# A change to a kernel

A Trainium2 kernel in raw Bass. Each change is traced through the code before it is run; then its result is given, and at the end why.

## The inputs

The reference program's inputs, by name, type and shape:

~~~text
x: float32 [64, 256, 257, 2]
L0_tok_sqrt_eig: float32 [1, 256, 257]
L0_tok_pct: float32 [257, 256, 256]
L0_attn_K: float32 [512, 512]
L0_attn_temperature: float32 [1]
L0_attn_bias: float32 [1]
L0_ffn_W: float32 [7, 160, 160]
L0_ffn_b: float32 [7, 160]
~~~

## The kernel

This version passes the check below. Parts that the changes do not touch are left out, as marked.

~~~python
from contextlib import ExitStack
import numpy as np
import concourse.bass as bass
from concourse import mybir
F32 = mybir.dt.float32
F32R = mybir.dt.float32r
U32 = mybir.dt.uint32
ACT = mybir.ActivationFunctionType
ALU = mybir.AluOpType
AX_X = mybir.AxisListType.X
P = 128
NB, NLAT, MMAX, NLON = 64, 256, 257, 512
TILES = NLAT // P
CH = NLON // P
EPS = 1e-5
GM = 8
GROUPS = (MMAX - 1) // GM
RING1 = 4
ROW = 40
OUT_LO, OUT_W = 128, 32
FAR = 1048576.0
HALF = NLON // 2
Q = NLON // 4
RE_EVEN, IM_EVEN, RE_ODD, IM_ODD = (0, Q + 1), (Q + 1, 2 * Q), (2 * Q, 3 * Q), (3 * Q, 4 * Q)
DFT_COLS = IM_ODD[1]
MID = 5
WCOLS = 2 * P
TJ = 8
MAGIC = 12582912.0
def wait(eng, sem, value):
    if isinstance(value, int) and value <= 0:
        return
    eng.wait_ge(sem, value)
class OnChip:
    def __init__(self, nc, ctx):
        def sb(name, shape, dt=F32):
            return ctx.enter_context(nc.sbuf_tensor(name, shape, dt))
        self.dft = sb("dft", [P, DFT_COLS])
        self.Khi = sb("Khi", [P, CH, NLON], F32R)
        self.Klo = sb("Klo", [P, CH, NLON], F32R)
# ... lines 41 to 45 left out
        self.bias = sb("bias", [P, 1])
        self.rows = sb("rows", [P, TILES])
        self.Whi = sb("Whi", [P, MID, WCOLS], F32R)
        self.Wlo = sb("Wlo", [P, MID, WCOLS], F32R)
        self.W5 = sb("W5", [P, MID, P + 32])
        self.W1 = sb("W1", [64, 4, P], F32R)
        self.W7 = sb("W7", [P, P + 32])
        self.fb = sb("fb", [P, 13])
        self.sel = sb("sel", [64, 2])
        self.iota = sb("iota", [P, 16])
        self.count_i = sb("count_i", [P, 1], U32)
        self.dc = sb("dc", [NB, NLAT])
def stage1_spectrum(nc, const, xs_in, pct_in, se_in, K_in, W1_in, Wm_in, others, spec, recs):
    with ExitStack() as ctx:
        def sb(name, shape, dt=F32):
            return ctx.enter_context(nc.sbuf_tensor(name, shape, dt))
        def sem(name):
            return ctx.enter_context(nc.semaphore(name))
        xg = sb("xg", [P, RING1, GM * 2, P])
        pg = sb("pg", [P, RING1, GM * 2, NLAT])
        cg = sb("cg", [P, 2, GM * 2, P])
        se = sb("se", [P, MMAX * 2])
        stage = sb("stage", [P, 2, GM, NLAT])
        rec0 = sb("rec0", [P, 8, ROW])
        Kf = sb("Kf", [P, CH, NLON])
        Wf = sb("Wf", [P, MID, WCOLS])
        W1f = sb("W1f", [64, 4, P])
        W1h = sb("W1h", [64, 4, P], F32R)
        bank = [ctx.enter_context(nc.psum_tensor(f"s1b{i}", [P, 2, NLAT], F32)) for i in range(8)]
        se_loaded = sem("se_loaded")
        loaded = [sem(f"s1_loaded{i}") for i in range(RING1)]
        scaled = sem("s1_scaled")
        summed = sem("s1_summed")
        copied = sem("s1_copied")
        stored = [sem(f"s1_stored{i}") for i in range(2)]
        const_loaded = sem("const_loaded")
        const_hi = sem("const_hi")
        const_lo = sem("const_lo")
        rec_filled = sem("rec_filled")
        rec_stored = sem("rec_stored")
        block = ctx.enter_context(nc.Block())
        @block.sync
        def _(sp):
            def load(g, b):
                sp.dma_start(xg[:, b], xs_in[:, bass.ds(g * GM * 2, GM * 2), :]).then_inc(loaded[b], 16)
                sp.dma_start(pg[:, b], pct_in[:, bass.ds(g * GM * 2, GM * 2), :]).then_inc(loaded[b], 16)
            sp.dma_start(se[:, :], se_in).then_inc(se_loaded, 16)
            for b in range(RING1):
                load(b, b)
                if b == 1:
                    for dst, src in ((Kf[:, :, :], K_in), (Wf[:, :, :], Wm_in), (W1f[:, :, :], W1_in), *others):
                        sp.dma_start(dst, src).then_inc(const_loaded, 16)
            with nc.sync.Fori(RING1, GROUPS - RING1 + 1, RING1) as g0:
                for b in range(RING1):
                    sp.wait_ge(summed, g0 + (b - RING1 + 1))
                    load(g0 + b, b)
            sp.wait_ge(summed, GROUPS - RING1 + 1)
            sp.dma_start(xg[:, 0, 0:2], xs_in[:, GROUPS * GM * 2:, :]).then_inc(loaded[0], 16)
            sp.dma_start(pg[:, 0, 0:2], pct_in[:, GROUPS * GM * 2:, :]).then_inc(loaded[0], 16)
        @block.vector
        def _(dve):
            def scale(g, b):
                wait(dve, summed, g - 1)
                nc.vector.tensor_tensor(
                    cg[:, b % 2], xg[:, b], se_view(g), ALU.mult).then_inc(scaled, 1)
            def se_view(g):
                v = se[:, bass.ds(g * GM * 2, GM * 2)]
                return v.unsqueeze(2).to_broadcast([P, GM * 2, P])
            def split_weights():
                dve.wait_ge(const_loaded, 16 * (3 + len(others)))
                dve.wait_ge(const_hi, 3)
                for lo, full, hi in ((const.Klo, Kf, const.Khi), (const.Wlo, Wf, const.Whi), (W1f, W1f, W1h)):
                    nc.vector.tensor_tensor(lo[:, :, :], full[:, :, :], hi[:, :, :].bitcast(F32),
                                            ALU.subtract).then_inc(const_lo, 1)
                dve.wait_ge(const_lo, 3)
                nc.vector.tensor_scalar(W1f[:, :, :], W1f[:, :, :], const.sel[:, 1:2], None, ALU.mult).then_inc(const_lo, 1)
                dve.wait_ge(const_lo, 4)
                nc.vector.scalar_tensor_tensor(
                    out=const.W1[:, :, :].rearrange("p a b -> p (a b)"),
                    in0=W1h[:, :, :].bitcast(F32).rearrange("p a b -> p (a b)"), scalar=const.sel[:, 0:1],
                    in1=W1f[:, :, :].rearrange("p a b -> p (a b)"), op0=ALU.mult, op1=ALU.add).then_inc(const_lo, 1)
            nc.vector.memset(rec0[:, :, 1:ROW], 0.0).then_inc(rec_filled, 1)
            nc.vector.memset(rec0[:, :, 0:1], FAR).then_inc(rec_filled, 1)
            dve.wait_ge(se_loaded, 16)
            for b in range(RING1):
                dve.wait_ge(loaded[b], 32)
                scale(b, b)
                if b == 1:
                    split_weights()
            dve.wait_ge(const_lo, 5)
            with nc.vector.Fori(RING1, GROUPS - RING1 + 1, RING1) as g0:
                for b in range(RING1):
                    dve.wait_ge(loaded[b], g0 * (32 // RING1) + 32)
                    scale(g0 + b, b)
            dve.wait_ge(loaded[0], 32 * (GROUPS // RING1 + 1))
            dve.wait_ge(summed, GROUPS - 1)
            nc.vector.tensor_tensor(
                cg[:, 0, 0:2], xg[:, 0, 0:2],
                se[:, GROUPS * GM * 2:].unsqueeze(2).to_broadcast([P, 2, P]), ALU.mult).then_inc(scaled, 1)
        @block.tensor
        def _(pe):
            def multiply(g, b):
                pe.wait_ge(scaled, g + 1)
                wait(pe, copied, (g - 1) * 4)
                for m in range(GM):
                    for h in range(2):
                        last = nc.tensor.matmul(bank[(b % 2) * 4 + m // 2][:, m % 2, :],
                                                cg[:, b % 2, m * 2 + h, :], pg[:, b, m * 2 + h, :],
                                                start=(h == 0), stop=(h == 1))
                last.then_inc(summed, 1)
            for b in range(RING1):
                multiply(b, b)
            with nc.tensor.Fori(RING1, GROUPS - RING1 + 1, RING1) as g0:
                for b in range(RING1):
                    multiply(g0 + b, b)
            pe.wait_ge(scaled, GROUPS + 1)
            pe.wait_ge(copied, (GROUPS - 1) * 4)
            for h in range(2):
                last = nc.tensor.matmul(bank[0][:, 0, :], cg[:, 0, h, :], pg[:, 0, h, :],
                                        start=(h == 0), stop=(h == 1))
            last.then_inc(summed, 1)
        @block.scalar
        def _(act):
            def copy_out(g, b):
                act.wait_ge(summed, g + 1)
                if isinstance(g, int):
                    wait(act, stored[b % 2], 32 * (g // 2))
                else:
                    act.wait_ge(stored[b % 2], g * 16 - 16 * (b % 2))
                if isinstance(g, int) and g == 0:
                    nc.scalar.copy(const.dc[:, :], bank[0][0:NB, 0, :])
                for j in range(4):
                    nc.scalar.copy(stage[:, b % 2, 2 * j:2 * j + 2, :],
                                   bank[(b % 2) * 4 + j][:, :, :]).then_inc(copied, 1)
                act.wait_ge(copied, g * 4 + 4)
                for c in range(2):
                    act.dma_start(spec[:, bass.ds(g * GM + c * NLAT, GM), :],
                                  stage[c * NB:(c + 1) * NB, b % 2]).then_inc(stored[b % 2], 16)
            for b in range(RING1):
                copy_out(b, b)
                if b == 0:
                    act.wait_ge(const_loaded, 16 * (3 + len(others)))
                    for hi, full in ((const.Khi, Kf), (const.Whi, Wf), (W1h, W1f)):
                        nc.scalar.copy(hi[:, :, :], full[:, :, :]).then_inc(const_hi, 1)
            with nc.scalar.Fori(RING1, GROUPS - RING1 + 1, RING1) as g0:
                for b in range(RING1):
                    copy_out(g0 + b, b)
            act.wait_ge(summed, GROUPS + 1)
            act.wait_ge(stored[0], 32 * (GROUPS // 2))
            nc.scalar.copy(stage[:, 0, 0, :], bank[0][:, 0, :]).then_inc(copied, 1)
            act.wait_ge(copied, GROUPS * 4 + 1)
            act.dma_start(spec[:, 0, :], stage[0:NB, 0, 0, :]).then_inc(stored[0], 16)
            act.wait_ge(stored[0], 32 * (GROUPS // 2) + 16)
            act.wait_ge(stored[1], 32 * (GROUPS // 2))
        @block.gpsimd
        def _(pool):
            pool.wait_ge(rec_filled, 2)
            view = recs.rearrange("(p q r) w -> p q r w", p=P, r=8)
            for q in range(NB * NLAT // (P * 8)):
                pool.dma_start(view[:, q], rec0[:, :, :]).then_inc(rec_stored, 16)
            pool.wait_ge(rec_stored, 16 * (NB * NLAT // (P * 8)))
def stage2_blocks(nc, const, spec, recs, out):
    with ExitStack() as ctx:
        def sb(name, shape, dt=F32):
            return ctx.enter_context(nc.sbuf_tensor(name, shape, dt))
        def sem(name):
            return ctx.enter_context(nc.semaphore(name))
        dft, Khi, Klo, band, w16 = const.dft, const.Khi, const.Klo, const.band, const.w16
        tri, ident, temp, bias, rows = const.tri, const.ident, const.temp, const.bias, const.rows
# ... lines 215 to 260 left out
        ps_dft = [ctx.enter_context(nc.psum_tensor(f"ps_dft{i}", [P, NLON], F32)) for i in range(2)]
        ps_kx = [ctx.enter_context(nc.psum_tensor(f"ps_kx{i}", [P, NLON], F32)) for i in range(2)]
        ps_av = [ctx.enter_context(nc.psum_tensor(f"ps_av{i}", [P, NLON], F32)) for i in range(2)]
        ps_l = ctx.enter_context(nc.psum_tensor("ps_l", [P, TILES, NLAT], F32))
        ps_pT = ctx.enter_context(nc.psum_tensor("ps_pT", [P, TILES, NLAT], F32))
        consts_set = sem("consts_set")
        pe_dcT = sem("pe_dcT")
# ... lines 268 to 315 left out
        block = ctx.enter_context(nc.Block())
        FIRST, LAST = -2, NB + 2
        LOOP = (7, NB - 5)
        def settled(eng):
            eng.nop(nofuse=True)
        def slots(eng, slot):
            for i in range(FIRST, LOOP[0]):
                slot(i, i % 4, lambda n: 0 <= n < NB)
            with eng.Fori(LOOP[0], LOOP[1] - 3, 4) as i0:
                for u in range(4):
                    slot(i0 + u, (LOOP[0] + u) % 4, lambda n: True)
            for i in range(LOOP[1], LAST + 1):
                slot(i, i % 4, lambda n: 0 <= n < NB)
        @block.sync
        def _(sp):
            def load(n, k):
                sp.dma_start(xt[:, k].rearrange("p (h q) w -> p h (q w)", h=2),
                             spec[n].rearrange("(h p q) w -> p h (q w)", h=2, q=2)).then_inc(x_loaded[k], 16)
            for n in range(4):
                load(n, n)
            def slot(i, k, has):
                if has(i + 6):
                    sp.wait_ge(pe_dft, (i + 2) * 2 + 2)
                    load(i + 6, (k + 2) % 4)
                if has(i - 2):
                    sp.wait_ge(act_out, (i - 2) * 2 + 2)
                    sp.dma_start(out[i - 2].rearrange("(t p) w -> p t w", p=P),
                                 o[:, k % 2]).then_inc(out_stored[k % 2], 16)
            for i in range(FIRST, LOOP[0]):
                slot(i, i % 4, lambda n: 0 <= n < NB)
            with nc.sync.Fori(LOOP[0], LOOP[1] - 7, 4) as i0:
                for u in range(4):
                    slot(i0 + u, (LOOP[0] + u) % 4, lambda n: True)
            for i in range(LOOP[1] - 4, LAST + 1):
                slot(i, i % 4, lambda n: 0 <= n < NB)
            sp.wait_ge(out_stored[0], 16 * NB // 2)
            sp.wait_ge(out_stored[1], 16 * NB // 2)
        @block.tensor
        def _(pe):
# ... lines 355 to 361 left out
            def keys(i, k):
                pe.wait_ge(dve_xTlo, i * 2 + 2)
                pe.wait_ge(act_xThi, i * 2 + 2)
                for b in range(2):
                    for e in (2 * b, 2 * b + 1):
                        last = product3(ps_kx[b][:, (e % 2) * NLAT:(e % 2 + 1) * NLAT],
                                        [(Khi[:, d, e * P:(e + 1) * P], Klo[:, d, e * P:(e + 1) * P],
                                          xThi[:, k % 2, d, :], xTlo[:, k % 2, d, :]) for d in range(CH)])
                    last.then_inc(pe_key, 1)
            def probs_T(n):
                pe.wait_ge(act_exp, n * 2 + 2)
                wait(pe, dve_pTlo, n)
                for t in range(TILES):
                    for s in range(TILES):
                        last = nc.tensor.transpose(ps_pT[:, s, t * P:(t + 1) * P],
                                                   pr[:, t, s * P:(s + 1) * P], ident[:, :])
                last.then_inc(pe_pT, 1)
            def inverse_dft(n, k):
                pe.wait_ge(x_loaded[k], n * 4 + (16 - 4 * k))
                for t in range(TILES):
                    wait(pe, dve_eo, (n - 1) * 4 + 2 * t + 2)
                    for src, cols in ((0, RE_EVEN), (2, IM_EVEN), (1, RE_ODD), (3, IM_ODD)):
                        last = nc.tensor.matmul(ps_dft[t][:, cols[0]:cols[1]], xt[:, k, src, t * P:(t + 1) * P],
                                                dft[:, cols[0]:cols[1]], start=True, stop=True)
                    last.then_inc(pe_dft, 1)
            def attend(n, k):
                pe.wait_ge(act_pThi, n + 1)
# ... lines 389 to 421 left out
            def slot(i, k, has):
                if has(i):
                    keys(i, k)
                if has(i - 3):
                    rank(i - 3, (k + 1) % 4)
                if has(i - 1):
                    probs_T(i - 1)
                if has(i + 2):
                    inverse_dft(i + 2, (k + 2) % 4)
                if has(i + 1):
                    x_T(i + 1, (k + 1) % 4)
                if has(i - 1):
                    attend(i - 1, (k + 3) % 4)
                if has(i):
                    logits(i, k)
# ... lines 437 to 443 left out
        def _(act):
            def slot(i, k, has):
                if has(i - 1):
                    act.wait_ge(pe_logit, i)
                    wait(act, pool_l, i - 1)
                    nc.scalar.activation(th[:, :, :], ps_l[:, :, :], ACT.Tanh,
                                         bias=bias[:, 0:1]).then_inc(act_tanh, 1)
                    act.wait_ge(pool_nmx, i)
                    wait(act, pe_pT, i - 1)
                    wait(act, dve_rsum, i - 3)
                    for t in range(TILES):
                        nc.scalar.activation(pr[:, t, :], lg[:, t, :], ACT.Exp, bias=nmx[:, t:t + 1],
                                             accum_out=ssum[:, (k + 1) % 2, t:t + 1]).then_inc(act_exp, 1)
                if has(i):
                    for b in range(2):
                        act.wait_ge(pe_key, i * 2 + b + 1)
                        wait(act, pe_logit, i)
                        nc.scalar.copy(keyhi[:, 2 * b:2 * b + 2, :].rearrange("p e w -> p (e w)"),
                                       ps_kx[b][:, :]).then_inc(act_keyhi, 1)
                if has(i - 3):
                    n = i - 3
                    act.wait_ge(pe_rank, n + 1)
                    wait(act, pool_idx, (n - 1) * 3)
                    nc.scalar.copy(pos[:, (k + 1) % 2, :], ps_l[:, 0, 0:3]).then_inc(act_pos, 1)
                if has(i - 1):
                    act.wait_ge(pe_pT, i)
                    wait(act, pe_av, (i - 1) * 2)
                    nc.scalar.copy(pThi[:, :, :], ps_pT[:, :, :]).then_inc(act_pThi, 1)
                if has(i + 1):
                    n = i + 1
                    act.wait_ge(dve_xn, n * 2 + 2)
                    wait(act, pe_av, (n - 3) * 2)
                    nc.scalar.copy(xnhi[:, (k + 1) % 4], xn[:, (k + 1) % 2]).then_inc(act_xnhi, 1)
                if has(i + 2):
                    n = i + 2
                    for t in range(TILES):
                        act.wait_ge(pe_dft, n * 2 + t + 1)
                        wait(act, dve_eo, (n - 1) * 4 + 2 * t + 2)
                        nc.scalar.copy(od[:, t, :], ps_dft[t][:, HALF:NLON]).then_inc(act_od, 1)
                if has(i + 1):
                    n = i + 1
                    for t in range(TILES):
                        act.wait_ge(pe_xT, n * 2 + t + 1)
                        wait(act, pe_logit, n - 1)
                        nc.scalar.copy(xThi[:, (k + 1) % 2, :, t * P:(t + 1) * P],
                                       ps_kx[t][:, :].rearrange("p (d w) -> p d w", d=CH)).then_inc(act_xThi, 1)
                if has(i - 2):
                    n = i - 2
                    act.wait_ge(pool_sc2, n * 3 + 3)
                    act.wait_ge(dve_h2, n * 2 + 2)
                    wait(act, pool_rec, (n - 1) * 4)
                    if isinstance(n, int):
                        wait(act, out_stored[k % 2], 16 * (n // 2))
                    else:
                        act.wait_ge(out_stored[k % 2], n * 8 - 8 * (k % 2))
                    for t in range(TILES):
                        nc.scalar.activation(o[:, k % 2, t], h2[:, k % 2, t], ACT.Identity,
                                             bias=sh2[:, k % 2, t:t + 1],
                                             scale=sc2[:, k % 2, t:t + 1]).then_inc(act_out, 1)
            slots(nc.scalar, slot)
# ... lines 504 to 636 left out
        def _(pool):
            def slot(i, k, has):
# ... lines 639 to 670 left out
                if has(i - 3):
# ... lines 672 to 681 left out
                    pool.wait_ge(pool_idx, n * 3 + 1)
                    nc.gpsimd.tensor_tensor(fidx[:, :], pos[:, r2, 0:2], nom[:, :], ALU.add).then_inc(pool_idx, 1)
                    pool.wait_ge(pool_idx, n * 3 + 2)
                    settled(pool)
                    nc.gpsimd.tensor_copy(idx[:, r4, :], fidx[:, :]).then_inc(pool_idx, 1)
                    nc.gpsimd.tensor_copy(rec[:, r4, :, 0], rows[:, :]).then_inc(pool_rec, 1)
                    nc.gpsimd.tensor_copy(rec[:, r4, :, 1:5],
                                          v4[:, r2, :].rearrange("p (t g) -> p t g", t=TILES)).then_inc(pool_rec, 1)
# ... lines 690 to 703 left out
                if has(i - 2):
                    n, r2 = i - 2, k % 2
                    pool.wait_ge(dve_mv2, n * 2 + 2)
                    settled(pool)
                    nc.gpsimd.tensor_scalar(ve[:, 1, :], mv2[:, r2, :, 1], EPS, None, ALU.add).then_inc(pool_ve, 1)
                    pool.wait_ge(pool_ve, n + 1 + (min(n + 4, NB) if isinstance(n, int) else n + 4))
                    nc.gpsimd.tensor_tensor(rstd2[:, r2, :], ve[:, 1, :], mhalf[:, :], ALU.pow).then_inc(pool_rstd2, 1)
                    pool.wait_ge(pool_rstd2, n + 1)
                    wait(pool, act_out, (n - 1) * 2)
                    settled(pool)
                    nc.gpsimd.tensor_scalar(sc2[:, r2, :], rstd2[:, r2, :], 1.0, None, ALU.add).then_inc(pool_sc2, 1)
                    nc.gpsimd.tensor_tensor(off[:, :], mv2[:, r2, :, 0], rstd2[:, r2, :], ALU.mult).then_inc(pool_sc2, 1)
                    pool.wait_ge(pool_sc2, n * 3 + 2)
                    nc.gpsimd.tensor_tensor(sh2[:, r2, :], dcT[:, :, bass.ds(n, 1)].rearrange("p t o -> p (t o)"), off[:, :],
                                            ALU.subtract).then_inc(pool_sc2, 1)
            pool.wait_ge(consts_set, 5)
            pool.wait_ge(dcT_set, 1)
            slots(nc.gpsimd, slot)
# ... lines 722 to 724 left out
def stage3_ffn(nc, const, recs, out):
    with ExitStack() as ctx:
        def sb(name, shape, dt=F32):
            return ctx.enter_context(nc.sbuf_tensor(name, shape, dt))
        def sem(name):
            return ctx.enter_context(nc.semaphore(name))
        Whi, Wlo, W5, W1, W7, fb, ident = const.Whi, const.Wlo, const.W5, const.W1, const.W7, const.fb, const.ident
# ... lines 732 to 744 left out
        ps_main = [ctx.enter_context(nc.psum_tensor(f"ps_main{i}", [P, 512], F32)) for i in range(5)]
        ps_x = [ctx.enter_context(nc.psum_tensor(f"ps_x{i}", [P, 512], F32)) for i in range(2)]
        ps_y = ctx.enter_context(nc.psum_tensor("ps_y", [P, 512], F32))
        start = sem("ffn_start")
        rec_loaded = [sem(f"rec_loaded{i}") for i in range(2)]
# ... lines 750 to 766 left out
        block = ctx.enter_context(nc.Block())
        LAYERS = MID + 1
        TOK = TJ * P
        STEPS = NB * NLAT // TOK
        TILES5 = 5
        DVE_HI, ACT_HI = (0, 2, 4), (1, 3)
        def steps(eng, ahead, body):
            count = eng.value_load(const.count_i[0:1, 0:1], min_val=0, max_val=NB * NLAT)
            with eng.If(count > 0):
                ahead()
            with eng.Fori(0, STEPS, 2) as s0:
                for u in range(2):
                    s = s0 + u
                    with eng.If(count > s * TOK):
                        body(s, u, lambda: eng.If(count > (s + 1) * TOK))
        @block.sync
        def _(sp):
            def load(s, u):
                sp.dma_start(rt[:, u], recs[bass.ds(s * TOK, TOK), :]
                             .rearrange("(p j) w -> p j w", p=P)).then_inc(rec_loaded[u], 16)
            def load_in_range(s, u):
                load(nc.s_assert_within(s, 0, STEPS - 1), u)
            def body(s, u, coming):
                with coming():
                    sp.wait_ge(rec_used, s + 1)
                    sp.nop(nofuse=True)
                    load_in_range(s + 1, 1 - u)
            sp.wait_ge(start, 2)
            steps(nc.sync, lambda: load(0, 0), body)
        @block.vector
        def _(dve):
# ... lines 798 to 822 left out
            def split(s, L):
                for g in range(TILES5):
                    split_tile(s, L, g)
            def results(s, u):
                r = rt[:, u]
                dve.wait_ge(pe_yT, s + 1)
                nc.vector.tensor_scalar(res[:, 0].rearrange("p (q a c) -> p q a c", q=2, a=2),
                                        ps_x[0][:, 0:2 * TJ].rearrange("p (c q a) -> p q a c", q=2, a=2),
                                        fb[:, 12:13], -1.0, ALU.add, ALU.max).then_inc(dve_res, 1)
                dve.wait_ge(dve_res, s * 4 + 1)
                nc.vector.tensor_scalar(res[:, 1], res[:, 0], 16.0, MAGIC, ALU.min, ALU.add).then_inc(dve_res, 1)
                dve.wait_ge(dve_res, s * 4 + 2)
                nc.vector.tensor_scalar(res[:, 2], res[:, 1], -MAGIC, 0.0, ALU.add, ALU.max).then_inc(dve_res, 1)
                dve.wait_ge(dve_res, s * 4 + 3)
                nc.vector.tensor_scalar(res[:, 3], res[:, 2], 15.0, None, ALU.min).then_inc(dve_res, 1)
                dve.wait_ge(dve_res, s * 4 + 4)
                nc.vector.tensor_tensor(hot[:, :, :], const.iota[:, :].unsqueeze(1).to_broadcast([P, 2 * TJ, 16]),
                                        res[:, 3].unsqueeze(2).to_broadcast([P, 2 * TJ, 16]), ALU.is_equal).then_inc(dve_hot, 1)
                dve.wait_ge(dve_hot, s + 1)
                dve.wait_ge(oc_free, s + 1)
# ... lines 843 to 847 left out
            def first():
                features(0, 0)
                split(0, 0)
# ... lines 851 to 862 left out
            dve.wait_ge(start, 2)
            steps(nc.vector, first, body)
        @block.scalar
        def _(act):
            def round_in(s):
                act.wait_ge(feat_T, s + 1)
                for a in range(2):
                    nc.scalar.copy(xin[:, a * 512:(a + 1) * 512], ps_x[a][0:64, :]).then_inc(xin_made, 1)
            def relu(s, L):
                for g in range(TILES5):
                    act.wait_ge(pe_layer, s * (TILES5 * LAYERS) + (TILES5 * L + g + 1))
                    col = (L if g < 4 else 6 + L)
                    nc.scalar.activation(act_f[:, L % 2, g], ps_main[g][:, :], ACT.Relu,
                                         bias=fb[:, col:col + 1]).then_inc(act_relu, 1)
                    if L < LAYERS - 1 and g in ACT_HI:
                        nc.scalar.activation(act_hi[:, L % 2, g], ps_main[g][:, :], ACT.Relu,
                                             bias=fb[:, col:col + 1]).then_inc(act_hi_made, 1)
            def first():
                round_in(0)
                relu(0, 0)
            def body(s, u, coming):
                for L in range(1, LAYERS - 2):
                    relu(s, L)
                with coming():
                    round_in(s + 1)
                for L in range(LAYERS - 2, LAYERS):
                    relu(s, L)
                with coming():
                    relu(s + 1, 0)
                act.wait_ge(pe_y, s + 1)
                nc.scalar.copy(y[:, :], ps_y[:, :]).then_inc(act_y, 1)
            steps(nc.scalar, first, body)
        @block.tensor
        def _(pe):
            def features_T(s):
                pe.wait_ge(feat_made, s * 5 + 5)
                pe.nop(nofuse=True)
                for j in range(TJ):
                    last = nc.tensor.transpose(ps_x[j // 4][0:64, (j % 4) * P:(j % 4 + 1) * P], feat[:, j, :], ident[:, :])
                last.then_inc(feat_T, 1)
            def first_layer(s):
                pe.wait_ge(xin_made, s * 2 + 2)
                for g in range(4):
                    wait(pe, act_relu, s * (TILES5 * LAYERS) - 4 + g)
                    nc.tensor.matmul(ps_main[g][:, :], W1[:, g // 2, :], xin[:, (g % 2) * 512:(g % 2 + 1) * 512],
                                     start=True, stop=True).then_inc(pe_layer, 1)
                wait(pe, act_relu, s * (TILES5 * LAYERS))
                for a in range(2):
                    last = nc.tensor.matmul(ps_main[4][:, :], W1[:, 2 + a, :], xin[:, a * 512:(a + 1) * 512],
                                            start=(a == 0), stop=(a == 1))
                last.then_inc(pe_layer, 1)
            def layer(s, L):
                w, src = L - 1, (L - 1) % 2
                def product(out_ap, cols, g, start, stop):
                    nc.tensor.matmul(out_ap, Whi[:, w, cols], act_hi[:, src, g], start=start, stop=False)
                    nc.tensor.matmul(out_ap, Whi[:, w, cols], act_lo[:, src, g], start=False, stop=False)
                    return nc.tensor.matmul(out_ap, Wlo[:, w, cols], act_hi[:, src, g], start=False, stop=stop)
                def split_ready(g):
                    pe.wait_ge(dve_lo, s * (TILES5 * MID) + (TILES5 * w + g + 1))
                def main(g, start):
                    split_ready(g)
                    return product(ps_main[g][:, :], slice(0, P), g, start, not start)
                def main_from_rest(g, stop):
                    at = slice(32 * g, 32 * g + 32)
                    return nc.tensor.matmul(ps_main[g][:, :], W5[at, w, 0:P], act_f[at, src, 4],
                                            start=not stop, stop=stop)
                def rest_from_main(g):
                    nc.tensor.matmul(ps_main[4][32 * g:32 * g + 32, :], W5[:, w, P:P + 32], act_f[:, src, g],
                                     start=True, stop=False)
# ... lines 932 to 944 left out
            def last_layer(s):
                src = (LAYERS - 1) % 2
                pe.wait_ge(act_relu, s * (TILES5 * LAYERS) + TILES5 * LAYERS)
                for g in range(4):
                    nc.tensor.matmul(ps_y[32 * g:32 * g + 32, :], W7[:, 0:32], act_f[:, src, g],
                                     start=True, stop=False)
                nc.tensor.matmul(ps_y[:, :], W7[:, 32:32 + P], act_f[:, src, 4],
                                 start=False, stop=True).then_inc(pe_y, 1)
            def results_T(s):
                pe.wait_ge(act_y, s + 1)
                for c in range(4):
                    last = nc.tensor.matmul(ps_x[0][:, c * 4:c * 4 + 4], y[:, c * P:(c + 1) * P], ident[:, 0:P:32],
                                            start=True, stop=True)
                last.then_inc(pe_yT, 1)
            def first():
                features_T(0)
                first_layer(0)
# ... lines 962 to 971 left out
            steps(nc.tensor, first, body)
        @block.gpsimd
        def _(pool):
            out_rows = out.rearrange("n k (g w) -> (n k g) w", w=OUT_W)
            def body(s, u, coming):
                pool.wait_ge(rec_used, s + 2)
                pool.nop(nofuse=True)
                for j in range(TJ):
                    nc.gpsimd.indirect_dma_start(
                        out=out_rows, out_offset=bass.IndirectOffsetOnAxis(ap=dest[:, j:j + 1], axis=0),
                        in_=oc[:, j, :], in_offset=None, bounds_check=NB * NLAT * (NLON // OUT_W) - 1,
                        oob_is_err=False).then_inc(scattered, 16)
                pool.wait_ge(scattered, s * (16 * TJ) + 16 * TJ)
                pool.sem_inc(oc_free, 1)
            nc.gpsimd.memset(oc[:, :, :], 0.0).then_inc(oc_free, 1)
            steps(nc.gpsimd, lambda: pool.nop(), body)
def build(nc, xs, pct, se, K, temp, bias, W1, Wm, W5, W7, fb, dft, band, w16, row, tri, ident, sel, iota, out):
    ctx = ExitStack()
    with ctx:
        spec = nc.dram_tensor("spec", (NB, 2 * NLAT, NLAT), F32, kind="Internal").ap()
        recs = nc.dram_tensor("recs", (NB * NLAT, ROW), F32, kind="Internal").ap()
        const = OnChip(nc, ctx)
        others = [(const.dft[:, :], dft), (const.band[:, :, :], band), (const.w16[:, :], w16), (const.tri[:, :], tri),
                  (const.ident[:, :], ident), (const.temp[:, :], temp.to_broadcast([P, 1])),
                  (const.bias[:, :], bias.to_broadcast([P, 1])), (const.rows[:, :], row), (const.W5[:, :, :], W5), (const.W7[:, :], W7),
                  (const.fb[:, :], fb), (const.sel[:, :], sel), (const.iota[:, :], iota)]
        stage1_spectrum(nc, const, xs, pct, se, K, W1, Wm, others, spec, recs)
        stage2_blocks(nc, const, spec, recs, out)
        stage3_ffn(nc, const, recs, out)
def constants():
    p = np.arange(P)[:, None].astype(np.float64)
    dft = np.zeros((P, DFT_COLS))
    def angle(odd, j):
        return 2 * np.pi * np.mod((2 * p + odd) * j[None, :], NLON) / NLON
    j = np.arange(Q + 1)
    jq = np.where(j[:Q] == 0, Q, j[:Q])
    dft[:, slice(*RE_EVEN)] = 2.0 * np.cos(angle(0, j))
    dft[0, slice(*RE_EVEN)] = np.cos(np.pi * j)
    dft[:, slice(*IM_EVEN)] = -2.0 * np.sin(angle(0, j[1:Q]))
    dft[:, slice(*RE_ODD)] = 2.0 * np.cos(angle(1, j[:Q]))
    dft[:, slice(*IM_ODD)] = -2.0 * np.sin(angle(1, jq))
    q = np.arange(NLAT)[:, None]
    t = np.arange(NLAT)[None, :]
    inside = (q - 6 <= t) & (t < q + 6)
    band = np.where(inside, 0.0, -10000.0).reshape(TILES, P, NLAT).transpose(1, 0, 2)
    w16 = np.tile(16.0 - np.arange(16), 4)[None, :].repeat(P, 0)
    row = (np.arange(TILES)[None, :] * P + np.arange(P)[:, None]) * 16.0 + OUT_LO // OUT_W
    tri = (np.arange(P)[:, None] < np.arange(P)[None, :])
    sel = np.zeros((64, 2))
    for at in (0, 32):
        sel[at:at + 4, 0] = 1.0
        sel[at + 4:at + 7, 1] = 1.0
    iota = np.arange(16)[None, :].repeat(P, 0)
    f = lambda a: np.ascontiguousarray(a, dtype=np.float32)
    return dict(dft=f(dft), band=f(band), w16=f(w16), row=f(row), tri=f(tri), ident=f(np.eye(P)),
                sel=f(sel), iota=f(iota))
def ffn_layout(W, b):
    T = W.transpose(0, 2, 1)
    W1 = np.zeros((64, 4, P), W.dtype)
# ... lines 1031 to 1036 left out
    Wm = np.zeros((P, MID, WCOLS), W.dtype)
    W5 = np.zeros((P, MID, P + 32), W.dtype)
# ... lines 1039 to 1045 left out
    W7 = np.zeros((P, P + 32), W.dtype)
    W7[:, 0] = T[6, 0:P, 2]
    fb = np.zeros((P, 13), b.dtype)
# ... lines 1049 to 1053 left out
    return dict(W1=W1, Wm=Wm, W5=W5, W7=W7, fb=fb)
def kernel(**inputs):
# ... lines 1056 to 1059 left out
    xs = x.reshape(NB, 2, P, MMAX, 2).transpose(2, 3, 1, 4, 0).reshape(P, MMAX * 2, P)
    pct = np.asarray(inputs["L0_tok_pct"]).reshape(MMAX, 2, P, NLAT).transpose(2, 0, 1, 3).reshape(P, MMAX * 2, NLAT)
    se = np.asarray(inputs["L0_tok_sqrt_eig"])[0].reshape(2, P, MMAX).transpose(1, 2, 0).reshape(P, MMAX * 2)
    K = np.asarray(inputs["L0_attn_K"]).reshape(CH, P, NLON).transpose(1, 0, 2)
# ... lines 1064 to 1068 left out
    for name, a in arrays.items():
        a = np.ascontiguousarray(a)
        sent[f"in_{name}_dram"] = a
        args.append(nc.dram_tensor(f"in_{name}_dram", a.shape, mybir.dt.from_np(a.dtype), kind="ExternalInput").ap())
    args.append(nc.dram_tensor("out_0_dram", (NB, NLAT, NLON), F32, kind="ExternalOutput").ap())
# ... lines 1074 to 1077 left out
~~~

## The check

Each version is built for the chip and then run in the instruction-level simulator with its race detector on. The run must end, and the outputs must be finite and agree with the reference within bounds. A version can fail by a data race, a semaphore race, a deadlock, NaN or inf, wrong values, a read of memory that it has not written, or a refusal by the build. The simulator fills memory that was never written with NaN and refuses most reads of bytes that still belong to an earlier tile.

## Change 1, to the kernel above

~~~diff
--- before.py
+++ after.py
@@ -13,9 +13,11 @@
 TILES = NLAT // P
 CH = NLON // P
 EPS = 1e-5
-GM = 8
+GM = 4
 GROUPS = (MMAX - 1) // GM
-RING1 = 4
+RING1 = 8
+SETS = 4
+PARTS = GM // 2
 ROW = 40
 OUT_LO, OUT_W = 128, 32
 FAR = 1048576.0
@@ -55,7 +57,11 @@
         self.iota = sb("iota", [P, 16])
         self.count_i = sb("count_i", [P, 1], U32)
         self.dc = sb("dc", [NB, NLAT])
-def stage1_spectrum(nc, const, xs_in, pct_in, se_in, K_in, W1_in, Wm_in, others, spec, recs):
+        self.rec0 = sb("rec0", [P, 8, ROW])
+        self.Wf = sb("Wf", [P, MID, WCOLS])
+        self.W1f = sb("W1f", [64, 4, P])
+        self.rec_filled = ctx.enter_context(nc.semaphore("rec_filled"))
+def stage1_spectrum(nc, const, xs_in, pct_in, se_in, K_in, others, spec):
     with ExitStack() as ctx:
         def sb(name, shape, dt=F32):
             return ctx.enter_context(nc.sbuf_tensor(name, shape, dt))
@@ -63,26 +69,27 @@
             return ctx.enter_context(nc.semaphore(name))
         xg = sb("xg", [P, RING1, GM * 2, P])
         pg = sb("pg", [P, RING1, GM * 2, NLAT])
-        cg = sb("cg", [P, 2, GM * 2, P])
+        cg = sb("cg", [P, SETS, GM * 2, P])
+        x_top = sb("x_top", [P, 2, P])
+        p_top = sb("p_top", [P, 2, NLAT])
+        c_top = sb("c_top", [P, 2, P])
         se = sb("se", [P, MMAX * 2])
-        stage = sb("stage", [P, 2, GM, NLAT])
-        rec0 = sb("rec0", [P, 8, ROW])
+        stage = sb("stage", [P, SETS, GM, NLAT])
         Kf = sb("Kf", [P, CH, NLON])
-        Wf = sb("Wf", [P, MID, WCOLS])
-        W1f = sb("W1f", [64, 4, P])
-        W1h = sb("W1h", [64, 4, P], F32R)
         bank = [ctx.enter_context(nc.psum_tensor(f"s1b{i}", [P, 2, NLAT], F32)) for i in range(8)]
         se_loaded = sem("se_loaded")
+        top_loaded = sem("top_loaded")
+        top_scaled = sem("top_scaled")
+        top_summed = sem("top_summed")
         loaded = [sem(f"s1_loaded{i}") for i in range(RING1)]
         scaled = sem("s1_scaled")
         summed = sem("s1_summed")
         copied = sem("s1_copied")
-        stored = [sem(f"s1_stored{i}") for i in range(2)]
+        stored = [sem(f"s1_stored{i}") for i in range(SETS)]
         const_loaded = sem("const_loaded")
         const_hi = sem("const_hi")
         const_lo = sem("const_lo")
-        rec_filled = sem("rec_filled")
-        rec_stored = sem("rec_stored")
+        dc_kept = sem("dc_kept")
         block = ctx.enter_context(nc.Block())
         @block.sync
         def _(sp):
@@ -90,121 +97,104 @@
                 sp.dma_start(xg[:, b], xs_in[:, bass.ds(g * GM * 2, GM * 2), :]).then_inc(loaded[b], 16)
                 sp.dma_start(pg[:, b], pct_in[:, bass.ds(g * GM * 2, GM * 2), :]).then_inc(loaded[b], 16)
             sp.dma_start(se[:, :], se_in).then_inc(se_loaded, 16)
+            sp.dma_start(x_top[:, :, :], xs_in[:, GROUPS * GM * 2:, :]).then_inc(top_loaded, 16)
+            sp.dma_start(p_top[:, :, :], pct_in[:, GROUPS * GM * 2:, :]).then_inc(top_loaded, 16)
             for b in range(RING1):
                 load(b, b)
-                if b == 1:
-                    for dst, src in ((Kf[:, :, :], K_in), (Wf[:, :, :], Wm_in), (W1f[:, :, :], W1_in), *others):
+                if b == RING1 // 2:
+                    for dst, src in ((Kf[:, :, :], K_in), *others):
                         sp.dma_start(dst, src).then_inc(const_loaded, 16)
             with nc.sync.Fori(RING1, GROUPS - RING1 + 1, RING1) as g0:
                 for b in range(RING1):
-                    sp.wait_ge(summed, g0 + (b - RING1 + 1))
+                    sp.wait_ge(summed, g0 * PARTS + (b - RING1 + 1) * PARTS)
                     load(g0 + b, b)
-            sp.wait_ge(summed, GROUPS - RING1 + 1)
-            sp.dma_start(xg[:, 0, 0:2], xs_in[:, GROUPS * GM * 2:, :]).then_inc(loaded[0], 16)
-            sp.dma_start(pg[:, 0, 0:2], pct_in[:, GROUPS * GM * 2:, :]).then_inc(loaded[0], 16)
         @block.vector
         def _(dve):
             def scale(g, b):
-                wait(dve, summed, g - 1)
+                wait(dve, summed, (g - SETS + 1) * PARTS)
                 nc.vector.tensor_tensor(
-                    cg[:, b % 2], xg[:, b], se_view(g), ALU.mult).then_inc(scaled, 1)
+                    cg[:, b % SETS], xg[:, b], se_view(g), ALU.mult).then_inc(scaled, 1)
             def se_view(g):
                 v = se[:, bass.ds(g * GM * 2, GM * 2)]
                 return v.unsqueeze(2).to_broadcast([P, GM * 2, P])
-            def split_weights():
-                dve.wait_ge(const_loaded, 16 * (3 + len(others)))
-                dve.wait_ge(const_hi, 3)
-                for lo, full, hi in ((const.Klo, Kf, const.Khi), (const.Wlo, Wf, const.Whi), (W1f, W1f, W1h)):
-                    nc.vector.tensor_tensor(lo[:, :, :], full[:, :, :], hi[:, :, :].bitcast(F32),
-                                            ALU.subtract).then_inc(const_lo, 1)
-                dve.wait_ge(const_lo, 3)
-                nc.vector.tensor_scalar(W1f[:, :, :], W1f[:, :, :], const.sel[:, 1:2], None, ALU.mult).then_inc(const_lo, 1)
-                dve.wait_ge(const_lo, 4)
-                nc.vector.scalar_tensor_tensor(
-                    out=const.W1[:, :, :].rearrange("p a b -> p (a b)"),
-                    in0=W1h[:, :, :].bitcast(F32).rearrange("p a b -> p (a b)"), scalar=const.sel[:, 0:1],
-                    in1=W1f[:, :, :].rearrange("p a b -> p (a b)"), op0=ALU.mult, op1=ALU.add).then_inc(const_lo, 1)
-            nc.vector.memset(rec0[:, :, 1:ROW], 0.0).then_inc(rec_filled, 1)
-            nc.vector.memset(rec0[:, :, 0:1], FAR).then_inc(rec_filled, 1)
             dve.wait_ge(se_loaded, 16)
+            dve.wait_ge(top_loaded, 32)
+            nc.vector.tensor_tensor(
+                c_top[:, :, :], x_top[:, :, :],
+                se[:, GROUPS * GM * 2:].unsqueeze(2).to_broadcast([P, 2, P]), ALU.mult).then_inc(top_scaled, 1)
+            nc.vector.memset(const.rec0[:, :, 1:ROW], 0.0).then_inc(const.rec_filled, 1)
+            nc.vector.memset(const.rec0[:, :, 0:1], FAR).then_inc(const.rec_filled, 1)
             for b in range(RING1):
                 dve.wait_ge(loaded[b], 32)
                 scale(b, b)
-                if b == 1:
-                    split_weights()
-            dve.wait_ge(const_lo, 5)
+                if b == RING1 - 1:
+                    dve.wait_ge(const_loaded, 16 * (1 + len(others)))
+                    dve.wait_ge(const_hi, 1)
+                    nc.vector.tensor_tensor(const.Klo[:, :, :], Kf[:, :, :], const.Khi[:, :, :].bitcast(F32),
+                                            ALU.subtract).then_inc(const_lo, 1)
+            dve.wait_ge(const_lo, 1)
             with nc.vector.Fori(RING1, GROUPS - RING1 + 1, RING1) as g0:
                 for b in range(RING1):
                     dve.wait_ge(loaded[b], g0 * (32 // RING1) + 32)
                     scale(g0 + b, b)
-            dve.wait_ge(loaded[0], 32 * (GROUPS // RING1 + 1))
-            dve.wait_ge(summed, GROUPS - 1)
-            nc.vector.tensor_tensor(
-                cg[:, 0, 0:2], xg[:, 0, 0:2],
-                se[:, GROUPS * GM * 2:].unsqueeze(2).to_broadcast([P, 2, P]), ALU.mult).then_inc(scaled, 1)
         @block.tensor
         def _(pe):
             def multiply(g, b):
                 pe.wait_ge(scaled, g + 1)
-                wait(pe, copied, (g - 1) * 4)
-                for m in range(GM):
-                    for h in range(2):
-                        last = nc.tensor.matmul(bank[(b % 2) * 4 + m // 2][:, m % 2, :],
-                                                cg[:, b % 2, m * 2 + h, :], pg[:, b, m * 2 + h, :],
-                                                start=(h == 0), stop=(h == 1))
-                last.then_inc(summed, 1)
+                wait(pe, copied, (g - SETS + 1) * PARTS)
+                for part in range(PARTS):
+                    for m in (2 * part, 2 * part + 1):
+                        for h in range(2):
+                            last = nc.tensor.matmul(bank[(b % SETS) * PARTS + part][:, m % 2, :],
+                                                    cg[:, b % SETS, m * 2 + h, :], pg[:, b, m * 2 + h, :],
+                                                    start=(h == 0), stop=(h == 1))
+                    last.then_inc(summed, 1)
+            pe.wait_ge(top_scaled, 1)
+            for h in range(2):
+                last = nc.tensor.matmul(bank[7][:, 1, :], c_top[:, h, :], p_top[:, h, :],
+                                        start=(h == 0), stop=(h == 1))
+            last.then_inc(top_summed, 1)
             for b in range(RING1):
+                if b == SETS - 1:
+                    pe.wait_ge(dc_kept, 1)
                 multiply(b, b)
             with nc.tensor.Fori(RING1, GROUPS - RING1 + 1, RING1) as g0:
                 for b in range(RING1):
                     multiply(g0 + b, b)
-            pe.wait_ge(scaled, GROUPS + 1)
-            pe.wait_ge(copied, (GROUPS - 1) * 4)
-            for h in range(2):
-                last = nc.tensor.matmul(bank[0][:, 0, :], cg[:, 0, h, :], pg[:, 0, h, :],
-                                        start=(h == 0), stop=(h == 1))
-            last.then_inc(summed, 1)
         @block.scalar
         def _(act):
             def copy_out(g, b):
-                act.wait_ge(summed, g + 1)
+                act.wait_ge(summed, g * PARTS + 1)
                 if isinstance(g, int):
-                    wait(act, stored[b % 2], 32 * (g // 2))
+                    wait(act, stored[b % SETS], 32 * (g // SETS))
                 else:
-                    act.wait_ge(stored[b % 2], g * 16 - 16 * (b % 2))
-                if isinstance(g, int) and g == 0:
-                    nc.scalar.copy(const.dc[:, :], bank[0][0:NB, 0, :])
-                for j in range(4):
-                    nc.scalar.copy(stage[:, b % 2, 2 * j:2 * j + 2, :],
-                                   bank[(b % 2) * 4 + j][:, :, :]).then_inc(copied, 1)
-                act.wait_ge(copied, g * 4 + 4)
+                    act.wait_ge(stored[b % SETS], g * (32 // SETS) - (32 // SETS) * (b % SETS))
+                for j in range(PARTS):
+                    if j > 0:
+                        act.wait_ge(summed, g * PARTS + j + 1)
+                    nc.scalar.copy(stage[:, b % SETS, 2 * j:2 * j + 2, :],
+                                   bank[(b % SETS) * PARTS + j][:, :, :]).then_inc(copied, 1)
+                    if isinstance(g, int) and g == 0 and j == 0:
+                        act.wait_ge(top_summed, 1)
+                        nc.scalar.copy(const.dc[:, :], stage[0:NB, 0, 0, :]).then_inc(dc_kept, 1)
+                        act.wait_ge(dc_kept, 1)
+                        nc.scalar.copy(stage[0:NB, 0, 0, :], bank[7][0:NB, 1, :]).then_inc(dc_kept, 1)
+                        act.wait_ge(dc_kept, 2)
+                act.wait_ge(copied, g * PARTS + PARTS)
                 for c in range(2):
                     act.dma_start(spec[:, bass.ds(g * GM + c * NLAT, GM), :],
-                                  stage[c * NB:(c + 1) * NB, b % 2]).then_inc(stored[b % 2], 16)
+                                  stage[c * NB:(c + 1) * NB, b % SETS]).then_inc(stored[b % SETS], 16)
             for b in range(RING1):
                 copy_out(b, b)
-                if b == 0:
-                    act.wait_ge(const_loaded, 16 * (3 + len(others)))
-                    for hi, full in ((const.Khi, Kf), (const.Whi, Wf), (W1h, W1f)):
-                        nc.scalar.copy(hi[:, :, :], full[:, :, :]).then_inc(const_hi, 1)
+                if b == RING1 // 2:
+                    act.wait_ge(const_loaded, 16 * (1 + len(others)))
+                    nc.scalar.copy(const.Khi[:, :, :], Kf[:, :, :]).then_inc(const_hi, 1)
             with nc.scalar.Fori(RING1, GROUPS - RING1 + 1, RING1) as g0:
                 for b in range(RING1):
                     copy_out(g0 + b, b)
-            act.wait_ge(summed, GROUPS + 1)
-            act.wait_ge(stored[0], 32 * (GROUPS // 2))
-            nc.scalar.copy(stage[:, 0, 0, :], bank[0][:, 0, :]).then_inc(copied, 1)
-            act.wait_ge(copied, GROUPS * 4 + 1)
-            act.dma_start(spec[:, 0, :], stage[0:NB, 0, 0, :]).then_inc(stored[0], 16)
-            act.wait_ge(stored[0], 32 * (GROUPS // 2) + 16)
-            act.wait_ge(stored[1], 32 * (GROUPS // 2))
-        @block.gpsimd
-        def _(pool):
-            pool.wait_ge(rec_filled, 2)
-            view = recs.rearrange("(p q r) w -> p q r w", p=P, r=8)
-            for q in range(NB * NLAT // (P * 8)):
-                pool.dma_start(view[:, q], rec0[:, :, :]).then_inc(rec_stored, 16)
-            pool.wait_ge(rec_stored, 16 * (NB * NLAT // (P * 8)))
-def stage2_blocks(nc, const, spec, recs, out):
+            for b in range(SETS):
+                act.wait_ge(stored[b], 32 * (GROUPS // SETS))
+def stage2_blocks(nc, const, ffn_consts, spec, recs, out):
     with ExitStack() as ctx:
         def sb(name, shape, dt=F32):
             return ctx.enter_context(nc.sbuf_tensor(name, shape, dt))
@@ -264,6 +254,8 @@
         ps_l = ctx.enter_context(nc.psum_tensor("ps_l", [P, TILES, NLAT], F32))
         ps_pT = ctx.enter_context(nc.psum_tensor("ps_pT", [P, TILES, NLAT], F32))
         consts_set = sem("consts_set")
+        rec_emptied = sem("rec_emptied")
+        ffn_loaded = sem("ffn_loaded")
         pe_dcT = sem("pe_dcT")
         dcT_set = sem("dcT_set")
         x_loaded = [sem(f"x_loaded{i}") for i in range(4)]
@@ -333,6 +325,12 @@
                              spec[n].rearrange("(h p q) w -> p h (q w)", h=2, q=2)).then_inc(x_loaded[k], 16)
             for n in range(4):
                 load(n, n)
+            sp.wait_ge(const.rec_filled, 2)
+            empty = recs.rearrange("(p q r) w -> p q r w", p=P, r=8)
+            for q in range(NB * NLAT // (P * 8)):
+                sp.dma_start(empty[:, q], const.rec0[:, :, :]).then_inc(rec_emptied, 16)
+            for dst, src in ffn_consts:
+                sp.dma_start(dst, src).then_inc(ffn_loaded, 16)
             def slot(i, k, has):
                 if has(i + 6):
                     sp.wait_ge(pe_dft, (i + 2) * 2 + 2)
@@ -348,6 +346,7 @@
                     slot(i0 + u, (LOOP[0] + u) % 4, lambda n: True)
             for i in range(LOOP[1] - 4, LAST + 1):
                 slot(i, i % 4, lambda n: 0 <= n < NB)
+            sp.wait_ge(ffn_loaded, 16 * len(ffn_consts))
             sp.wait_ge(out_stored[0], 16 * NB // 2)
             sp.wait_ge(out_stored[1], 16 * NB // 2)
         @block.tensor
@@ -718,6 +717,7 @@
                                             ALU.subtract).then_inc(pool_sc2, 1)
             pool.wait_ge(consts_set, 5)
             pool.wait_ge(dcT_set, 1)
+            pool.wait_ge(rec_emptied, 16 * (NB * NLAT // (P * 8)))
             slots(nc.gpsimd, slot)
             for r in range(4):
                 pool.wait_ge(rec_sent[r], 32 * (NB // 4))
@@ -745,7 +745,11 @@
         ps_main = [ctx.enter_context(nc.psum_tensor(f"ps_main{i}", [P, 512], F32)) for i in range(5)]
         ps_x = [ctx.enter_context(nc.psum_tensor(f"ps_x{i}", [P, 512], F32)) for i in range(2)]
         ps_y = ctx.enter_context(nc.psum_tensor("ps_y", [P, 512], F32))
+        W1h = sb("W1h", [64, 4, P], F32R)
+        W1r = sb("W1r", [64, 4, P])
         start = sem("ffn_start")
+        weight_hi = sem("weight_hi")
+        weight_lo = sem("weight_lo")
         rec_loaded = [sem(f"rec_loaded{i}") for i in range(2)]
         rec_used = sem("rec_used")
         oc_free = sem("oc_free")
@@ -860,6 +864,18 @@
             nc.vector.memset(feat[:, :, :], 0.0).then_inc(start, 1)
             nc.vector.memset(rt[:, :, :, :], 0.0).then_inc(rec_used, 1)
             nc.vector.memset(res[:, :, :], 0.0).then_inc(start, 1)
+            dve.wait_ge(weight_hi, 2)
+            nc.vector.tensor_tensor(W1r[:, :, :], const.W1f[:, :, :], W1h[:, :, :].bitcast(F32),
+                                    ALU.subtract).then_inc(weight_lo, 1)
+            nc.vector.tensor_tensor(Wlo[:, :, :], const.Wf[:, :, :], Whi[:, :, :].bitcast(F32),
+                                    ALU.subtract).then_inc(weight_lo, 1)
+            dve.wait_ge(weight_lo, 1)
+            nc.vector.tensor_scalar(W1r[:, :, :], W1r[:, :, :], const.sel[:, 1:2], None, ALU.mult).then_inc(weight_lo, 1)
+            dve.wait_ge(weight_lo, 3)
+            nc.vector.scalar_tensor_tensor(
+                out=W1[:, :, :].rearrange("p a b -> p (a b)"),
+                in0=W1h[:, :, :].bitcast(F32).rearrange("p a b -> p (a b)"), scalar=const.sel[:, 0:1],
+                in1=W1r[:, :, :].rearrange("p a b -> p (a b)"), op0=ALU.mult, op1=ALU.add).then_inc(weight_lo, 1)
             dve.wait_ge(start, 2)
             steps(nc.vector, first, body)
         @block.scalar
@@ -891,6 +907,8 @@
                     relu(s + 1, 0)
                 act.wait_ge(pe_y, s + 1)
                 nc.scalar.copy(y[:, :], ps_y[:, :]).then_inc(act_y, 1)
+            nc.scalar.copy(W1h[:, :, :], const.W1f[:, :, :]).then_inc(weight_hi, 1)
+            nc.scalar.copy(Whi[:, :, :], const.Wf[:, :, :]).then_inc(weight_hi, 1)
             steps(nc.scalar, first, body)
         @block.tensor
         def _(pe):
@@ -969,6 +987,7 @@
                     first_layer(s + 1)
                 last_layer(s)
                 results_T(s)
+            pe.wait_ge(weight_lo, 4)
             steps(nc.tensor, first, body)
         @block.gpsimd
         def _(pool):
@@ -993,10 +1012,11 @@
         const = OnChip(nc, ctx)
         others = [(const.dft[:, :], dft), (const.band[:, :, :], band), (const.w16[:, :], w16), (const.tri[:, :], tri),
                   (const.ident[:, :], ident), (const.temp[:, :], temp.to_broadcast([P, 1])),
-                  (const.bias[:, :], bias.to_broadcast([P, 1])), (const.rows[:, :], row), (const.W5[:, :, :], W5), (const.W7[:, :], W7),
-                  (const.fb[:, :], fb), (const.sel[:, :], sel), (const.iota[:, :], iota)]
-        stage1_spectrum(nc, const, xs, pct, se, K, W1, Wm, others, spec, recs)
-        stage2_blocks(nc, const, spec, recs, out)
+                  (const.bias[:, :], bias.to_broadcast([P, 1])), (const.rows[:, :], row)]
+        ffn_consts = [(const.Wf[:, :, :], Wm), (const.W1f[:, :, :], W1), (const.W5[:, :, :], W5), (const.W7[:, :], W7),
+                      (const.fb[:, :], fb), (const.sel[:, :], sel), (const.iota[:, :], iota)]
+        stage1_spectrum(nc, const, xs, pct, se, K, others, spec)
+        stage2_blocks(nc, const, ffn_consts, spec, recs, out)
         stage3_ffn(nc, const, recs, out)
 def constants():
     p = np.arange(P)[:, None].astype(np.float64)
~~~

### Trace

1. The diff in order.
 - Constants: `GM` 8→4, `GROUPS` 32→64, `RING1` 4→8, new `SETS`=4, `PARTS`=2.
 - `OnChip`: adds `rec0`, `Wf`, `W1f` and semaphore `rec_filled`.
 - Stage 1 buffers: `cg` and `stage` get 4 sets; adds `x_top`, `p_top`, `c_top`; removes `W1h` and the local `rec0`, `Wf`, `W1f`; adds `top_loaded`, `top_scaled`, `top_summed`, `dc_kept`; four `stored`.
 - Stage 1 sync: top row is loaded first, constants at b=4, ring waits in units of `PARTS`.
 - Stage 1 vector: top product first, `split_weights` removed, only `Klo` made here.
 - Stage 1 tensor: top product into `bank[7][:, 1, :]`; `summed` counts parts; `dc_kept` wait before group 3.
 - Stage 1 scalar: copies per part, and a swap of the m=0 row through `stage`, `const.dc` and bank 7; the tail is removed.
 - Stage 1 gpsimd block removed; the emptying of `recs` moves to stage 2 sync, with a pool wait on `rec_emptied`.
 - Stage 2 also loads `ffn_consts`; stage 3 splits the weights, with `weight_hi` and `weight_lo`.

2. Space. Is stage 1 still inside SBUF? `xg` is 8*8*512 = 32768 bytes, `pg` 65536, `cg` 16384, `stage` 16384, all as before. `Kf` is 8192, `se` 2056, top buffers 1024+2048+1024. That makes 145416 bytes. Const grows by 1280+5120+2048 = 8448, and stays near 47 KB as far as its declarations can be estimated. The sum is near 193000, well under the roughly 208 KiB usable. Stage 2 and stage 3 totals are in left-out lines; their growth is 8448 bytes, plus 4096 for `W1h` and `W1r` in stage 3.

3. Load ring. `Fori(8, 57, 8)` runs g0 = 8 ... 56. For g=8, b=0 the sync wait is 16-14 = 2: both parts of group 0. For g=39, b=7 it is 64+0 = 64: groups 0 to 31, and slot 7 last held group 31. For g=63 it is 112, groups 0 to 55. DVE waits `loaded[b]` for g0*4+32: 64 at g0=8 and 256 at g0=56, which is 8 loads of 32. A slot's next two DMAs are issued only after its group was summed, and that group's scale waited for the full count, so no increments of two loads mix.

4. `cg` and bank reuse. `scale(4)` waits `summed` 2, so group 0 was consumed; `scale(63)` waits 120, groups 0 to 59. `multiply(4)` waits `copied` 2, group 0's two copies; `multiply(63)` waits 120. Banks are (b%4)*2+part, so group 3 uses banks 6 and 7. Groups 0 to 3 have a `copied` target at or below zero, and `wait` returns without waiting. That is harmless for banks 0 to 6, which nothing used before in this stage. Bank 7 is different and is followed in step 6.

5. The m=0 swap on ACT, group 0. The lines are:
 `nc.scalar.copy(stage[:, b % SETS, 2 * j:2 * j + 2, :], ...).then_inc(copied, 1)`
 `act.wait_ge(top_summed, 1)`
 `nc.scalar.copy(const.dc[:, :], stage[0:NB, 0, 0, :]).then_inc(dc_kept, 1)`
 Is the read of `stage` ordered after the write? The only wait between them is on `top_summed`, which PE raises after the top product. PE issues that before group 0, and it depends only on `top_scaled`; it carries nothing about ACT's copy. The wait `act.wait_ge(copied, g * PARTS + PARTS)` comes later. The older code read `bank[0]` directly here, after `summed`, so it had no such dependence. The Trainium skill's VectorE page warns that a same-engine read-after-write is not made safe by the queue, and reports stale ScalarE results as well. The kernel itself waits between dependent instructions of one engine, for instance on `dve_res`. This is an unordered write and read of `stage[0:64, 0, 0, :]`.

6. Bank 7. Who uses it before the ring does? PE writes columns of `bank[7][:, 1, :]` with the top product. ACT reads them in
 `nc.scalar.copy(stage[0:NB, 0, 0, :], bank[7][0:NB, 1, :]).then_inc(dc_kept, 1)`.
 This is the second increment of `dc_kept`: the first belongs to the `const.dc` copy, and ACT waits for that value 1 before it issues the bank 7 read. PE's guard is
 `if b == SETS - 1: pe.wait_ge(dc_kept, 1)`.
 At value 1 the bank 7 read has not even been allowed to start. PE may then run `multiply(3, 3)`: `scaled` 4 needs only loads and the initial scales, since `scale(3)` has target 0, and `copied` has target 0. Part 0 writes bank 6 and part 1 writes `bank[7][:, 0, :]` and `bank[7][:, 1, :]`.

7. Could another chain order that read before group 3's write? `scaled` comes from DVE, which before scale 3 has waited on `se_loaded`, `top_loaded` and `loaded`, none raised by ACT. `summed` and `top_summed` are PE's own. The next ACT signal PE waits for is `copied` 2, before group 4, after the write. So no path exists. The same bytes on partitions 0 to 63 are read by ACT and overwritten by PE, and the bank and quadrants coincide too. The PSUM page says two engines in one bank and quadrant at once collide, so waiting on value 1 leaves both hazards open.

8. The rest of ACT stage 1. After value 1 the overwrite of `stage` row 0 follows the `const.dc` read; after `dc_kept` 2 and `copied` 2 the two DMAs go out. `stored` for g=13, b=5 asks 104-8 = 96, three earlier uses of set 1; the final wait is 512 = 32*16. The content is right: m=0 goes to `const.dc`, the top row to `spec[:, 0, :]`.

9. Deadlock in the constants? ACT waits for 16*9 after `copy_out(4)`; sync issues those nine DMAs at b=4 with no wait in front. DVE waits `const_hi` after scale 7, and ACT reaches it with groups 0 to 4 only. PE's top product waits for `top_scaled`, which DVE issues first. No cycle is visible.

10. Stage 2. `const.rec_filled` reaches 2 from two memsets in stage 1. Sync sends 16 DMAs to `recs`, and pool waits 256 before `slots`, so record writes issued by pool come after. The pool lines that send records are left out. `ffn_loaded` is awaited before sync leaves, before stage 3 reads `Wf`, `W1f` and `sel`.

11. Stage 3. ACT raises `weight_hi` twice; DVE waits 2. `W1r` is written (1), `Wlo` (2), `W1r` scaled after waiting 1 (3), `W1` after waiting 3 (4). PE waits 4 before its steps, which covers `Whi` as well. All new operands are in SBUF with 64 or 128 partitions starting at 0.

12. Weighing. Two unordered pairs exist in stage 1, both in group 0's swap or just after. The `stage` read after the copy is met first and is present on every schedule. If same-queue order were credited there, the bank 7 pair remains, since PE's wait is met by the increment before the read. Ring counts, space and the moved weight work hold. The forecast is a data race, not a hang or a build refusal; wrong values would only be its consequence.

Verdict before the run: it fails with a data race (chance of passing: 4 in 100).

### Result

The version failed with a data race.

~~~text
RaceCondition: Single-core race (core 0)
READ(stage) without proper synchronization with prior op WRITE(stage) which is Activation instruction #1, but this READ is only synchronized with Activation instructions through #0.
Prior Instruction I-611 : ACT TensorCopy wait:S[s1_summed]>=1 out=[dt.float32@stage_set:[[4096, 128], [1, 512]]] in=[dt.float32@s1b0_set:[[512, 128], [1, 512]]]  update:S[s1_copied]++1
Current Instruction I-613 : ACT TensorCopy wait:S[top_summed]>=1 out=[dt.float32@dc_set:[[256, 64], [1, 256]]] in=[dt.float32@stage_set:[[4096, 64], [1, 256]]]  update:S[dc_kept]++1
~~~

## Trying a fix

Step 5 found it: I-611 writes `stage` and raises `s1_copied` to 1; I-613 reads it after waiting only for `top_summed`. A wait for `copied` 1 is missing. Steps 6 and 7 found the bank 7 pair, where PE must wait for `dc_kept` 2.

~~~diff
--- before.py
+++ after.py
@@ -157,5 +157,5 @@
             for b in range(RING1):
                 if b == SETS - 1:
-                    pe.wait_ge(dc_kept, 1)
+                    pe.wait_ge(dc_kept, 2)
                 multiply(b, b)
             with nc.tensor.Fori(RING1, GROUPS - RING1 + 1, RING1) as g0:
@@ -176,4 +176,5 @@
                                    bank[(b % SETS) * PARTS + j][:, :, :]).then_inc(copied, 1)
                     if isinstance(g, int) and g == 0 and j == 0:
+                        act.wait_ge(copied, 1)
                         act.wait_ge(top_summed, 1)
                         nc.scalar.copy(const.dc[:, :], stage[0:NB, 0, 0, :]).then_inc(dc_kept, 1)
~~~

ACT reads and then overwrites row 0 of `stage` only after its first copy is complete. PE writes bank 7 in group 3 only after ACT's read has raised `dc_kept` to 2. Neither wait closes a cycle: ACT needs the top product and group 0, both issued before PE's guard. Space and semaphore totals stay the same. The left-out record sends and the stage 2 and stage 3 space are the remaining risk, and it is small. Chance of passing: 90 in 100.

The patched version passed the check.

The run confirms that the patched version passes the whole check; it was not run on a chip. The second hunk orders the `stage` pair, and the first makes PE wait for the end of the bank 7 read. No part of the change is given up. The hunks ran together, so the first is not proven alone; its need rests on the code.

## Why change 1 failed

The rule that decides the case is the message's: a read of bytes that the same engine wrote earlier needs an explicit drain of that engine in between, or a wait that shows the write complete, through the write's own increment or one ordered after it. The kernel before the change read `bank[0][0:NB, 0, :]` after `summed`, so its `const.dc` copy did not depend on an ACT write.

The bank 7 pair has its own rule: a wait must count the increment of the access that it has to follow, or one ordered after that access.

Whether the `stage` pair harms a chip is unclear. The Trainium skill's VectorE page denies that queue order suffices, but what it measured is a stale `[P,1]` statistic or accumulator operand and the last ≈32 bf16 columns that one VectorE instruction wrote, read by the VectorE copy after it. This read takes the first 256 of 512 columns on ScalarE, which is a different case.

The trace in hindsight. The forecast was right, and step 5 decided it. Step 6 is false in "has not even been allowed to start": ACT waits for `dc_kept` 1 before the bank 7 read, so value 1 allows the read and releases PE's guard alike; PE did not wait for value 2, which marks the read's completion. The bank 7 hazard of steps 6 and 7 still stands in the failing version by the code, but the run stopped at the first fault and did not report it. The patched version's pass supports the ring counts of steps 3, 4 and 8 and the moved weight work of step 11 in the simulator. Step 2's totals for stages 2 and 3 and step 10's record sends rested on left-out lines.

To carry over. When a copy's source moves from PSUM to an SBUF buffer the same engine has just written, look for a wait on the writer's own increment or on one ordered after it. When one semaphore counts several steps, check that each waiter's value is reached only once the access it must follow is complete.
